# A change to a kernel

A Trainium2 kernel in raw Bass. Each change is traced through the code before it is run; then its result is given, and at the end why.

## The inputs

From the reference program:

~~~python
kernel_name = 'mk_adj_preln_d4_adj_r2_f03cf6'
~~~

The reference program's inputs, by name, type and shape:

~~~text
x: float32 [4096, 128]
adj: float32 [4096, 4096]
L0_gnn_W: float32 [128, 128]
L0_gnn_b: float32 [128]
L1_gnn_W: float32 [128, 128]
L1_gnn_b: float32 [128]
L2_gnn_weight: float32 [128, 128]
L2_gnn_a_l: float32 [128]
L2_gnn_a_r: float32 [128]
L2_gnn_b: float32 [128]
L3_gnn_gat_W: float32 [3, 128, 128]
L3_gnn_gat_a: float32 [3, 256, 1]
L3_gnn_edge_Wih: float32 [384, 128]
L3_gnn_edge_Whh: float32 [384, 128]
L3_gnn_edge_bih: float32 [384]
L3_gnn_edge_bhh: float32 [384]
L3_gnn_node_Wih: float32 [384, 128]
L3_gnn_node_Whh: float32 [384, 128]
L3_gnn_node_bih: float32 [384]
L3_gnn_node_bhh: float32 [384]
~~~

## The kernel

This version passes the check below. Parts that the changes do not touch are left out, as marked.

~~~python
import itertools
from contextlib import ExitStack
import concourse.bass as bass
from concourse import mybir
from concourse.alu_op_type import AluOpType as ALU
ACT = mybir.ActivationFunctionType
AX = mybir.AxisListType
F32 = mybir.dt.float32
F32R = mybir.dt.float32r
BF16 = mybir.dt.bfloat16
I32 = mybir.dt.int32
FP8 = mybir.dt.float8e4
P = 128
N = 4096
T = N // P
W = 512
C = N // W
Q = W // P
G = T // Q
UNIT = Q * W
HEADS = 3
# ... lines 22 to 26 left out
WINDOWS = P // (3 * HEADS)
STEP = 120.0
LIFT = 78.0
VCOLS = 3 * HEADS * WINDOWS
ECOLS = 3 * 2 * HEADS + 1
EPAD = 32
WHOLE = 1
SCORES = 2 * HEADS
RING_EDGE = 6
RING_OUT = 4
MASKS = 4
ROWS_AHEAD = 2
MLOADS = 8
HIGHS = 3
# ... lines 41 to 47 left out
LN_STEPS = {"deg": 5, "agg0": 6, "agg1": 6, "gat": 11}
LN_ROOT = {"deg": 3, "agg0": 4, "agg1": 4, "gat": 9}
GAT_TAKEN = 5
# ... lines 51 to 57 stand in the diff
    if isinstance(c, int):
        return slice(step * c + off, step * c + off + size)
    return bass.ds(c * step + off, size)
class Steps:
    def __init__(self, eng, sem, k, c):
        self.eng, self.sem, self.k, self.base, self.n = eng, sem, k, c * k, 0
    def inc(self, instruction):
        self.n += 1
        instruction.then_inc(self.sem, 1)
    def link(self, instruction):
        self.inc(instruction)
        self.eng.wait_ge(self.sem, self.base + self.n)
    def done(self):
        assert self.n == self.k, (self.sem, self.n)
def block_rows(g, first=0, end=2 * Q):
# ... lines 73 to 80 stand in the diff
    with ExitStack() as ctx:
        def sb(name, shape, dt=F32):
            return ctx.enter_context(nc.sbuf_tensor(name, shape, dt))
        def sem(name):
            return ctx.enter_context(nc.semaphore(name))
# ... lines 86 to 135 left out
        e6 = sb("e6", [P, T * SCORES])
# ... lines 137 to 141 left out
        wconst = sb("wconst", [P, 2 * WINDOWS])
        inv32 = sb("inv32", [P, 1])
        shift = sb("shift", [P, HEADS * WINDOWS])
# ... lines 145 to 153 left out
        degp = reg4[:, 512:512 + 2 * T]
# ... lines 155 to 173 left out
        made = [plus_minus(work, b) for b in range(MASKS - 1)] + [plus_minus(temps, 3)]
        sums_sb = hn[:, :]
        signs = [b[:, 0:UNIT // 4] for b in (hT, outT)]
        SPLIT = (Q - WHOLE) * W
        def edge_hi(n):
            first = (MASKS - 1) * UNIT // 2 + (n % HIGHS) * SPLIT
            return a_hi[:, first:first + SPLIT]
        kept = [plus_minus(ring[:, RING_OUT * UNIT:G * UNIT], b) for b in range(MLOADS)]
        VB = Q * HEADS * WINDOWS
        dsum, dok, dwin = (hn[:, i * VB:(i + 1) * VB] for i in range(3))
# ... lines 184 to 189 stand in the diff
            b = n % GROUPS
            size = HEADS * W
            if b < 5:
# ... lines 193 to 211 left out
        s_rows = [sem(f"row_half_loaded{i}") for i in range(G)]
# ... lines 213 to 216 left out
        s_degd, s_dega, s_degs = sem("degree_half_dve"), sem("degree_half_act"), sem("degree_steps")
        s_degr = sem("degree_root")
        NODE = ("deg", "agg0", "agg1", "gat")
        s_ln, s_root, s_hturn, s_hT, s_proj, s_pkeep = (
            {p: sem(f"{p}_{what}") for p in NODE}
# ... lines 222 to 227 left out
        PASSES = ("agg0", "agg1", "gat", "edge", "norm", "out")
        s_mm = {p: sem(f"{p}_unit_multiplied") for p in PASSES}
        s_sum, s_turn = ({p: sem(f"{p}_{what}") for p in ("agg1", "edge", "norm")}
# ... lines 231 to 233 left out
        s_gmm = s_mm["gat"]
        s_hkept = sem("gat_h_kept")
        s_fix = {p: sem(f"{p}_diagonal_cleared") for p in ("edge", "out")}
# ... lines 237 to 239 left out
        s_stored = [sem(f"masks_stored{b}") for b in range(MASKS)]
        s_mload = [sem(f"masks_loaded{b}") for b in range(MLOADS)]
        s_ee, s_prep, s_ptop, s_vexp = sem("edge_steps"), sem("prep_steps"), sem("prep_top"), sem("prep_exp")
# ... lines 243 to 250 left out
        s_src, s_gm, s_ga, s_gv, s_ct, s_res = ({p: sem(f"{p}_{what}") for p in ("edge", "out")}
# ... lines 252 to 256 left out
        SLOTS = {"agg0": G, "agg1": G, "gat": G, "edge": RING_EDGE, "out": RING_OUT}
        arrival, landed = {}, [0] * G
        for p in SLOTS:
# ... lines 260 to 269 stand in the diff
        def loaded(p, c, g):
            n = c * G + g
            return s_unit[n % SLOTS[p]], arrival[p, n]
        def ring_at(p, g, off=0, size=UNIT, c=0):
            slot = (c * G + g) % SLOTS[p]
            return slice(slot * UNIT + off, slot * UNIT + off + size)
        def unit_read(p, n):
            return (s_y, (n + 1) * Q) if p == "out" else (s_mm[p], n + 1)
# ... lines 278 to 280 left out
        block = ctx.enter_context(nc.Block())
        @block.sync
        def _(sp):
            sp.dma_start(x[:, :].rearrange("p (t f) -> p t f", f=P),
                         x_d.rearrange("(t p) f -> p t f", p=P)).then_inc(s_xin, 16)
            for dst, src in ((cols, col_d), (rows, row_d), (wts, w_d), (diag, diag_d)):
                sp.dma_start(dst[:, :], src).then_inc(s_const, 16)
# ... lines 288 to 294 stand in the diff
                t, slot = g * Q + i // 2, STREAM.index(("row", g, i)) % G
                sp.dma_start(ring[:, slot * UNIT:(slot + 1) * UNIT],
                             rows_d[t * P:(t + 1) * P, i % 2 * UNIT:(i % 2 + 1) * UNIT]).then_inc(s_rows[i], 16)
            def load_unit(g, c):
                n, slot = c * G + g, STREAM.index(("unit", g, c)) % G
                sp.dma_start(ring[:, slot * UNIT:(slot + 1) * UNIT],
                             cols_d[n * P:(n + 1) * P, :]).then_inc(s_unit[slot], 16)
            for n, (kind, g, i) in enumerate(STREAM):
                if n >= G:
                    given_back(n % G, STREAM[n - G])
# ... lines 305 to 308 left out
                if n == 2 * G:
                    sp.dma_start(gru[:, :], gru_d).then_inc(s_gru, 16)
            user = {block_slot(G - 1, c)[0]: ("agg0", block_unit(G - 1, c)) for c in range(C)}
            def load(p, n):
                slot = n % SLOTS[p]
                sp.wait_ge(*unit_read(*user[slot]))
                user[slot] = (p, n)
                sp.dma_start(ring[:, slot * UNIT:(slot + 1) * UNIT],
                             cols_d[n * P:(n + 1) * P, :]).then_inc(s_unit[slot], 16)
            def store_masks(n):
# ... lines 319 to 331 stand in the diff
                    load(p, n)
            for n in range(RING_EDGE):
                load("edge", n)
            for n in range(C * G):
                store_masks(n)
                if n + RING_EDGE < C * G:
# ... lines 338 to 344 stand in the diff
            def spread(first_row, c, dst):
                return sp.dma_start(dst.rearrange("p (k i) -> p k i", k=HEADS),
                                    lines_d[first_row:first_row + HEADS, c * W:(c + 1) * W].unsqueeze(0)
                                    .to_broadcast([P, HEADS, W]))
            def load_guards(c):
                sp.wait_ge(s_line, 16 * (c + 1))
                if c > 1:
                    sp.wait_ge(s_clamp, (c - 1) * T)
                    sp.wait_ge(s_relu, (c - 1) * T)
                spread(0, c, guards_at(c)).then_inc(s_guards[c % 2], 16)
            def load_dens(c):
                if c:
                    sp.wait_ge(s_nk, HEADS * c)
# ... lines 358 to 364 stand in the diff
            for n in range(RING_OUT, C * G):
                load("out", n)
                if n % G == 6:
# ... lines 368 to 371 left out
        @block.gpsimd
        def _(pool):
# ... lines 374 to 378 left out
        @block.scalar
        def _(act):
# ... lines 381 to 383 left out
            def project_keep(p, c):
                act.wait_ge(s_proj[p], c + 1)
                if p == "agg0":
                    act.activation(reg3[:, at(c, W, 0, W)], bank[c][:, :], ACT.Identity,
                                   bias=cols[:, 0:1]).then_inc(s_pkeep[p], 1)
                else:
# ... lines 390 to 402 stand in the diff
                act.activation(d[:, 3:5, :], d[:, 1:3, :], ACT.Sqrt).then_inc(s_degr, 1)
            def support_hT(c):
                act.wait_ge(s_hturn["deg"], c + 1)
# ... lines 406 to 408 left out
            def support_keep(c):
                act.wait_ge(s_proj["deg"], c + 1)
                act.activation(reg3[:, c * W:(c + 1) * W], bank[7][:, :], ACT.Copy).then_inc(s_pkeep["deg"], 1)
            root("deg", 0)
            for c in range(C):
                if c == Q:
# ... lines 415 to 425 stand in the diff
            def layer_hT(c):
                act.wait_ge(s_hturn["agg0"], c + 1)
                act.wait_ge(s_proj["deg"] if c == 0 else s_proj["agg0"], c if c else C)
# ... lines 429 to 442 left out
            def exponentials(first, end):
                act.wait_ge(s_pkeep["agg1"], end // Q)
                v = elr[:, 2 * first:2 * end].rearrange("p (t h) -> p h t", h=2)
                tiles_ = slice(first, end)
                act.activation(el02[:, tiles_], v[:, 0, :], ACT.Exp, scale=SLOPE).then_inc(s_e02, 1)
                act.activation(er02[:, tiles_], v[:, 1, :], ACT.Copy, scale=SLOPE).then_inc(s_e02, 1)
                act.activation(er08[:, tiles_], v[:, 1, :], ACT.Copy, scale=1 - SLOPE).then_inc(s_e02, 1)
            for p in ("agg1",):
# ... lines 451 to 455 left out
                def keep_sum(p, c):
                    act.wait_ge(s_mm[p], c * G)
# ... lines 458 to 461 left out
                    act.activation(outT[:, :], bank[(c - 1) % 2][:, :], ACT.Copy).then_inc(s_sum[p], 1)
                for c in range(C):
                    for g in range(G):
# ... lines 465 to 475 left out
                        if g >= 4 or c:
                            act.wait_ge(s_mm[p], c * G + (g - 3))
                        elif g == 0:
                            act.wait_ge(s_dega, T)
                        act.activation(a_hi[:, (g % 4) * UNIT:(g % 4 + 1) * UNIT],
                                       ring[:, ring_at(p, g)], ACT.Copy).then_inc(s_ahi[p], 1)
# ... lines 482 to 484 left out
            def store_hT(c):
                act.wait_ge(s_hturn["gat"], c)
                act.activation(reg2[:, at(c, W, -W, W)], bank[3][:, :], ACT.Copy).then_inc(s_hT["gat"], 1)
# ... lines 488 to 490 left out
            for c in range(C):
                for g in range(G):
# ... lines 493 to 513 left out
                    else:
                        act.wait_ge(s_mm["agg1"], G * C - 3 + n)
# ... lines 516 to 520 left out
                    act.activation(gunit(n)[:, 0:2 * W], gunit(n)[:, 0:2 * W], ACT.Exp).then_inc(s_gexp, 1)
                    act.wait_ge(s_grelu, 2 * (n + 1))
                    for q in (2, 3):
                        m, y = g * Q + q, gunit(n)[:, q * W:(q + 1) * W]
                        act.activation(y, y, ACT.Exp, bias=er02[:, m:m + 1]).then_inc(s_gexp, 1)
# ... lines 526 to 537 left out
            def high_parts(n):
                c, g = n // G, n % G
                if n == 0:
                    act.wait_ge(s_mm["gat"], G * C)
                    act.wait_ge(s_gy, G * C)
                if c == 0:
                    act.wait_ge(s_hkept, g + 1)
                    act.activation(h_hi[:, g * W:(g + 1) * W], reg1[:, g * W:(g + 1) * W],
                                   ACT.Copy).then_inc(s_hhi, 1)
                if n >= HIGHS:
                    act.wait_ge(s_mm["edge"], n - HIGHS + 1)
                act.activation(edge_hi(n), ring[:, ring_at("edge", g, WHOLE * W, SPLIT, c=c)],
                               ACT.Copy).then_inc(s_ehi, 1)
# ... lines 551 to 558 left out
            def keep_edge(c):
                act.wait_ge(s_mm["edge"], c * G)
# ... lines 561 to 564 left out
                act.activation(sums_sb, bank[(c - 1) % 2][:, :], ACT.Copy).then_inc(s_sum["edge"], 1)
                if c > 1:
                    act.wait_ge(s_gm["edge"], c - 1)
                act.activation(e_temps[0], bank[2 + (c - 1) % 2][:, :], ACT.Copy).then_inc(s_src["edge"], 1)
            def gates(p, c):
                gr, gz = (e_temps if p == "edge" else n_temps)[1:3]
                b = 4 * PARTS.index(p)
                act.wait_ge(s_gm[p], c)
                if c > 1:
                    act.wait_ge(s_gv[p], (c - 1) * CELL_STEPS)
                act.activation(gr, bank[5][:, :], ACT.Tanh, bias=gb[:, b:b + 1], scale=0.5)
                act.activation(gz, bank[6][:, :], ACT.Tanh, bias=gb[:, b + 1:b + 2], scale=0.5).then_inc(s_ga[p], 1)
# ... lines 577 to 580 left out
            for c in range(C):
                for g in range(G):
# ... lines 583 to 591 left out
                    if c and g == 7:
                        gates("edge", c)
                    if n + 2 < C * G:
# ... lines 595 to 606 stand in the diff
                if c > 1:
                    act.wait_ge(s_turn["norm"], c - 1)
                act.activation(outT[0:VCOLS, :], bank[(c - 1) % 2][0:VCOLS, :], ACT.Copy).then_inc(s_sum["norm"], 1)
            def guards(c):
                act.wait_ge(s_ne, (c - 1) * NORM_STEPS + NORM_EXP)
                act.activation(gd[:, 5 * Q * HEADS:6 * Q * HEADS], gd[:, 4 * Q * HEADS:5 * Q * HEADS],
                               ACT.Exp).then_inc(s_nexp, 1)
            def guard_rows(c):
# ... lines 615 to 617 left out
                act.activation(linebuf[:, :], bank[3 if c < C else 0][0:SCORES, :], ACT.Copy).then_inc(s_nrow, 1)
# ... lines 619 to 625 left out
            def keep_edge_support(c):
# ... lines 627 to 629 left out
                act.activation(n_temps[0], bank[0][:, :], ACT.Copy, scale=1.0 / HEADS).then_inc(s_src["out"], 1)
# ... lines 631 to 634 left out
            def first_clamps(n):
# ... lines 636 to 640 left out
                elif n >= 5:
                    act.wait_ge(s_mm["norm"], G * C)
# ... lines 643 to 647 left out
            for c in range(C):
                for t in range(T):
# ... lines 650 to 666 left out
                    act.activation(tiles(n), tiles(n), ACT.Exp, scale=-1.0).then_inc(s_exp, 1)
# ... lines 668 to 673 left out
        def _(dve):
# ... lines 675 to 689 left out
            def constants():
                dve.wait_ge(s_const, 16 * 4)
                for cell in range(2):
                    bi, bh = 9 + 6 * cell, 12 + 6 * cell
                    dve.tensor_tensor(gb[:, 4 * cell:4 * cell + 2], cols[:, bi:bi + 2], cols[:, bh:bh + 2], ALU.add)
                    dve.tensor_copy(gb[:, 4 * cell + 2:4 * cell + 3], cols[:, bi + 2:bi + 3])
                    last = dve.tensor_copy(gb[:, 4 * cell + 3:4 * cell + 4], cols[:, bh + 2:bh + 3])
                s = Steps(dve, s_gb, 1, 0)
                s.link(last)
                s.done()
                gb_v = gb[:, :].rearrange("p (c g) -> p c g", g=4)[:, :, 0:2]
                s = Steps(dve, s_dw, 2, 0)
                s.inc(dve.tensor_scalar(gb_v, gb_v, 0.5, None, ALU.mult))
                dve.wait_ge(s_pw, 1)
                dve.tensor_copy(wlr[:, :], bank[1][:, 0:2])
                dve.tensor_copy(wel[:, :], bank[1][:, 0:1].to_broadcast([P, P]))
                dve.tensor_copy(wa[:, :].rearrange("p (h k) -> p h k", h=2),
                                bank[1][:, 2:2 + SCORES].rearrange("p (k h) -> p h k", h=2))
                s.inc(dve.tensor_copy(b2all[:, :], bank[0][:, 0:P]))
                s.done()
            def per_tile(ap):
                return ap.rearrange("p (q f) -> p q f", q=Q)
            def norm_in(s, c):
# ... lines 713 to 719 left out
                s.inc(dve.tensor_scalar(rstd[:, 0:Q], mv[:, 1:2 * Q:2], EPS, None, ALU.add))
            def norm_out(s, p, c, cc, dst=hn):
                dve.wait_ge(s_root[p], cc)
                s.link(dve.reciprocal(rstd[:, 2 * Q:3 * Q], rstd[:, Q:2 * Q]))
                for q in range(Q):
                    last = dve.tensor_scalar(dst[:, q * P:(q + 1) * P], x[:, at(c, W, q * P, P)],
                                             mv[:, 2 * q:2 * q + 1], rstd[:, 2 * Q + q:2 * Q + q + 1],
                                             ALU.subtract, ALU.mult)
                return last
            dve.wait_ge(s_xin, 16)
            def row_sum(t):
                slot = row_slot(t, 0)
                dve.wait_ge(s_rows[2 * (t % Q)], 16 * (t // Q + 1))
                dve.tensor_reduce(degp[:, 2 * t:2 * t + 1], ring[:, slot * UNIT:(slot + 1) * UNIT],
# ... lines 734 to 741 stand in the diff
                both = deg[:, :].rearrange("p (s t) -> p s t", t=T)[:, :, tiles_]
                s.link(dve.tensor_tensor(d[0], parts[:, 0, tiles_], parts[:, 1, tiles_], ALU.add))
                s.link(dve.tensor_scalar(d[0], d[0], 1.0, None, ALU.add))
                dve.tensor_scalar(d[2], d[0], 1.0e-30, None, ALU.max)
                s.inc(dve.scalar_tensor_tensor(d[1], d[0], 0.0, d[0], ALU.is_equal, ALU.add))
                dve.wait_ge(s_degr, g + 1)
                s.link(dve.reciprocal(both[:, 5:7, :], both[:, 3:5, :]))
                dve.scalar_tensor_tensor(dinv0[:, tiles_], d[0], 0.0, both[:, 5, :], ALU.not_equal, ALU.mult)
                s.link(dve.scalar_tensor_tensor(dinv1[:, tiles_], d[0], 0.0, both[:, 6, :], ALU.is_gt, ALU.mult))
                s.done()
                dve.wait_ge(s_pkeep["deg"], g + 1)
                dve.tensor_tensor(per_tile(reg1[:, g * W:(g + 1) * W]), per_tile(reg3[:, g * W:(g + 1) * W]),
                                  spread(dinv0[:, tiles_], P), ALU.mult).then_inc(s_scale["agg0"], 1)
            for c in range(C):
                s = Steps(dve, s_ln["deg"], LN_STEPS["deg"], c)
                norm_in(s, c)
                if c:
# ... lines 759 to 771 stand in the diff
            def layer_stats(c):
                dve.wait_ge(s_pkeep["agg0"], c + 1)
                dve.bn_stats(bnst[:, 6 * c:6 * c + 6], reg3[:, c * W:(c + 1) * W]).then_inc(s_bnstat, 1)
            for c in range(C):
                s = Steps(dve, s_ln["agg0"], LN_STEPS["agg0"], c)
                dve.wait_ge(s_mm["agg0"], block_unit(G - 1, c) + 1)
                for q in range(Q):
                    xq = x[:, c * W + q * P:c * W + (q + 1) * P]
                    last = dve.scalar_tensor_tensor(xq, bank[c][:, q * P:(q + 1) * P],
                                                    dinv0[:, c * Q + q:c * Q + q + 1], xq, ALU.mult, ALU.add)
# ... lines 782 to 787 left out
                s.inc(norm_out(s, "agg0", c, c + 1, layer_hn(c)))
# ... lines 789 to 791 left out
            def scale(g):
                s = Steps(dve, s_scale["agg1"], 3, g)
                dve.wait_ge(s_bnturn, g + 1)
                s.link(dve.tensor_tensor(per_tile(hn[:, :]), per_tile(bank[2][:, :]),
                                         spread(dinv1[:, g * Q:(g + 1) * Q], P), ALU.mult))
                s.link(dve.tensor_copy(s_hi[:, g * W:(g + 1) * W], hn[:, :]))
                s.link(dve.tensor_tensor(s_lo[:, g * W:(g + 1) * W], hn[:, :],
                                        s_hi[:, g * W:(g + 1) * W].bitcast(F32), ALU.subtract))
                s.done()
            def bn_norm(g):
                if g:
                    dve.wait_ge(s_bnturn, g)
                dve.tensor_scalar(outT[:, :], reg3[:, g * W:(g + 1) * W], bnmv[:, 0:1], bnmv[:, 5:6],
                                  ALU.subtract, ALU.mult).then_inc(s_bnnorm, 1)
            def agg_nodes_in(p, c, s):
                dinv = dinv1
                dve.wait_ge(s_turn[p], c)
                for q in range(Q):
                    xq = x[:, at(c, W, q * P - W, P)]
                    last = dve.scalar_tensor_tensor(xq, bank[2][:, q * P:(q + 1) * P], dinv[:, at(c, Q, q - Q, 1)],
                                                    xq, ALU.mult, ALU.add)
# ... lines 813 to 826 left out
            for p in ("agg1",):
                for c in range(C):
# ... lines 829 to 831 left out
                    for g in range(G):
# ... lines 833 to 846 left out
                        dve.tensor_tensor(a_lo[:, ring_at(p, g)], ring[:, ring_at(p, g)],
                                          a_hi[:, (g % 4) * UNIT:(g % 4 + 1) * UNIT].bitcast(F32),
                                          ALU.subtract).then_inc(s_alo[p], 1)
            spv, smv = (a.rearrange("p (t e) -> p t e", e=EPAD) for a in (sp_all, sm_all))
            def clear_tables():
                dve.wait_ge(s_mm["agg1"], G * C)
# ... lines 853 to 855 left out
            def gat_nodes_in(c, s):
                e = el02[:, at(c, Q, -Q, Q)]
                dve.wait_ge(s_mm["gat"], c * G)
# ... lines 859 to 901 left out
            def gat_max(n):
# ... lines 903 to 908 left out
                else:
                    dve.wait_ge(s_mm["agg1"], G * C - 3 + n)
# ... lines 911 to 917 left out
            for c in range(C):
                s = Steps(dve, s_ln["gat"], LN_STEPS["gat"], c - 1)
                for g in range(G):
# ... lines 921 to 942 left out
                    dve.scalar_tensor_tensor(y, y, 0.0, gunit(n), ALU.not_equal, ALU.mult).then_inc(s_gy, 1)
# ... lines 944 to 954 left out
            def masks(n):
                b = n % MASKS
                if n >= MASKS:
                    dve.wait_ge(s_mm["edge"], n - MASKS + 1)
                    dve.wait_ge(s_stored[b], 16 * (n // MASKS))
# ... lines 960 to 969 left out
            def low_parts(n):
                c, g = n // G, n % G
                if c == 0:
                    dve.wait_ge(s_hhi, g + 1)
                    dve.tensor_tensor(h_lo[:, g * W:(g + 1) * W], reg1[:, g * W:(g + 1) * W],
                                      h_hi[:, g * W:(g + 1) * W].bitcast(F32), ALU.subtract).then_inc(s_hlo, 1)
                dve.wait_ge(s_ehi, n + 1)
                rest = ring_at("edge", g, WHOLE * W, SPLIT, c=c)
                dve.tensor_tensor(a_lo[:, rest], ring[:, rest], edge_hi(n).bitcast(F32),
                                  ALU.subtract).then_inc(s_elo, 1)
# ... lines 980 to 998 left out
            def cell_end(p, c, s):
# ... lines 1000 to 1003 left out
                if c > 1:
                    dve.wait_ge(s_ct[p], c - 1)
                s.inc(dve.scalar_tensor_tensor(cells, gr, 0.5, gn, ALU.mult, ALU.add))
                s.done()
            def result(p, c):
                dve.wait_ge(s_ct[p], c)
                if p == "out" and c > 1:
                    dve.wait_ge(s_store, (c - 1) * 16)
                for q in range(Q):
                    xq = x[:, at(c, W, q * P - W, P)]
                    dst = xq if p == "edge" else res[:, q * P:(q + 1) * P]
                    last = dve.scalar_tensor_tensor(dst, bank[5][:, q * P:(q + 1) * P],
                                                    diag[:, at(c, Q, q - Q, 1)], xq, ALU.mult, ALU.add)
# ... lines 1017 to 1020 left out
            s = Steps(dve, s_ln["gat"], LN_STEPS["gat"], C - 1)
# ... lines 1022 to 1026 left out
            for c in range(C):
                if c > 1:
                    s = Steps(dve, s_gv["edge"], CELL_STEPS, c - 2)
# ... lines 1030 to 1044 left out
                        masks(n + 2)
                    clear(n + 3)
            s = Steps(dve, s_gv["edge"], CELL_STEPS, C - 2)
            cell_in("edge", C - 1, s)
# ... lines 1049 to 1055 stand in the diff
            s.inc(dve.tensor_reduce(top[:, HEADS:HEADS + 1], cnt[:, :], AX.X, ALU.max))
            dve.wait_ge(s_ptop, 1)
            H4 = HEADS + 1
            s.link(dve.tensor_reduce(top[0:H4, 4:5], bank[2][0:H4, 0:P], AX.X, ALU.max))
            s.inc(dve.tensor_scalar(top[0:H4, 8:8 + H4], ident[0:H4, 0:H4], top[0:H4, 4:5], None, ALU.mult))
            dve.wait_ge(s_ptop, 2)
            dve.tensor_scalar(flag[0:1, 0:1], bank[2][0:1, P + HEADS:P + H4], 0.0, None, ALU.is_gt).then_inc(s_flag, 1)
            s.link(dve.tensor_scalar(top[:, 12:12 + HEADS], bank[2][:, P:P + HEADS], ROUND, None, ALU.add))
            s.link(dve.tensor_scalar(c0[:, 0:HEADS], top[:, 12:12 + HEADS], ROUND, 1.0, ALU.subtract, ALU.add))
            s.link(dve.tensor_scalar(c0[:, HEADS:2 * HEADS], c0[:, 0:HEADS], -1.0, None, ALU.mult))
            s.link(dve.tensor_scalar(c0[:, 2 * HEADS:3 * HEADS], c0[:, 0:HEADS], -(STEP * WINDOWS + LIFT), None, ALU.add))
            for k in range(HEADS):
                last = dve.tensor_scalar(shift[:, k * WINDOWS:(k + 1) * WINDOWS], wconst[:, 0:WINDOWS],
                                         c0[:, HEADS + k:HEADS + k + 1], None, ALU.add)
            s.link(last)
            for k, ne in enumerate((ne0, ne1)):
                dve.tensor_scalar(ne[:, :].unsqueeze(2),
                                  e6[:, :].rearrange("p (t e) -> p t e", e=SCORES)[:, :, k:k + 1],
                                  -1.0, None, ALU.mult)
            ev = e6[:, :].rearrange("p (t e) -> p t e", e=SCORES)
            dve.tensor_tensor(d_e[:, :].rearrange("p (t e) -> p t e", e=HEADS), ev[:, :, 0:HEADS],
                              ev[:, :, HEADS:SCORES], ALU.subtract)
# ... lines 1078 to 1107 stand in the diff
            cell_end("edge", C, s)
            def norm_nodes_in(c, s):
                def g_at(i):
                    return gd[:, i * Q * HEADS:(i + 1) * Q * HEADS]
                def win(a):
                    return a.rearrange("p (n b) -> p n b", b=WINDOWS)
                dve.wait_ge(s_turn["norm"], c)
                vv = bank[2 if c < C else 0][:, 0:Q * VCOLS].rearrange("p (t v) -> p t v", v=VCOLS)
                dv = dsum.rearrange("p (t v) -> p t v", v=KW)
                s.link(dve.tensor_scalar(dv, vv[:, :, 2 * KW:3 * KW], 1 / MASK_VALUE, None, ALU.mult))
                for part in (1, 0):
                    s.link(dve.scalar_tensor_tensor(dv, vv[:, :, part * KW:(part + 1) * KW], 1 / MASK_VALUE, dv,
                                                    ALU.mult, ALU.add))
                s.link(dve.tensor_scalar(dok, dsum, WINDOW_MIN, None, ALU.is_ge))
                s.link(dve.tensor_tensor(win(dwin), win(dok), spread(wconst[:, WINDOWS:2 * WINDOWS], Q * HEADS, 1), ALU.mult))
                s.link(dve.tensor_reduce(g_at(0), win(dwin), AX.X, ALU.max))
                s.link(dve.tensor_tensor(win(dsel), win(dwin), spread(g_at(0), WINDOWS), ALU.is_equal))
                s.link(dve.tensor_tensor(dsel, dsel, dok, ALU.mult))
                s.link(dve.tensor_tensor(dsel, dsel, dsum, ALU.mult))
                s.link(dve.tensor_reduce(g_at(1), win(dsel), AX.X, ALU.add))
                s.link(dve.tensor_scalar(g_at(2), g_at(0), STEP, None, ALU.mult))
                g2 = g_at(2).rearrange("p (t k) -> p t k", k=HEADS)
                s.link(dve.tensor_tensor(g2, g2, spread(c0[:, 2 * HEADS:3 * HEADS], Q, 1), ALU.add))
                s.link(dve.tensor_scalar(g_at(3), g_at(1).bitcast(I32), LN2 / 2 ** 23, 0.1 - 127 * LN2,
                                         ALU.mult, ALU.add))
                s.link(dve.tensor_tensor(g_at(6), g_at(2), g_at(3), ALU.add))
                s.inc(dve.tensor_tensor(g_at(4), g_at(2), g_at(6), ALU.subtract))
            def norm_nodes_out(c, s):
# ... lines 1136 to 1138 left out
                s.link(dve.tensor_tensor(g_at(0), g_at(1), g_at(5), ALU.mult))
# ... lines 1140 to 1143 left out
                dve.tensor_copy(nv[:, :, 0:HEADS], g_at(6).rearrange("p (t k) -> p t k", k=HEADS))
                s.inc(dve.reciprocal(nv[:, :, HEADS:SCORES], g_at(0).rearrange("p (t k) -> p t k", k=HEADS)))
                s.done()
# ... lines 1147 to 1153 stand in the diff
            def take_chunk(c):
                dve.wait_ge(s_used, c * T)
                dve.wait_ge(s_dens, 16 * c)
                if c > 1:
                    dve.wait_ge(s_es, c - 1)
                for k in range(HEADS):
                    dve.tensor_tensor(nk[:, k * W:(k + 1) * W], bank[1 + k][:, :],
                                      rden[:, k * W:(k + 1) * W], ALU.mult).then_inc(s_nk, 1)
            def clamps(n, negatives):
# ... lines 1163 to 1167 left out
                elif n >= 5:
                    dve.wait_ge(s_mm["norm"], G * C)
                s = Steps(dve, s_slow, SLOW_STEPS, n)
                if negatives:
                    if n == 0:
                        dve.wait_ge(s_mm["norm"], G * C)
# ... lines 1174 to 1179 left out
                for k in range(0 if negatives else on_act(t), HEADS):
                    arg = guard(c, k)
                    if negatives:
                        s.link(dve.scalar_tensor_tensor(slow, nmask, d_e[:, t * HEADS + k:t * HEADS + k + 1],
                                                        arg, ALU.mult, ALU.add))
                        arg = slow
                    last = dve.tensor_scalar(tiles(n)[:, k * W:(k + 1) * W], arg,
                                             e6[:, t * SCORES + k:t * SCORES + k + 1], 0.0, ALU.subtract, ALU.max)
# ... lines 1188 to 1190 left out
            def out_pass(negatives):
                for n in range(AHEAD):
                    clamps(n, negatives)
                for c in range(C):
                    s = Steps(dve, s_gv["out"], CELL_STEPS, c - 1)
                    for t in range(T):
# ... lines 1197 to 1206 left out
                        dve.tensor_tensor(tv, tv, spread(ring[:, ring_at("out", g, q * W, W)], HEADS, 1),
                                          ALU.mult).then_inc(s_y, 1)
# ... lines 1209 to 1232 left out
        def _(pe):
# ... lines 1234 to 1277 left out
            def support(c):
                pe.wait_ge(s_ln["deg"], (c + 1) * LN_STEPS["deg"])
                if c:
                    pe.wait_ge(s_hT["deg"], c)
                turn(bank[6], hn).then_inc(s_hturn["deg"], 1)
                pe.wait_ge(s_hT["deg"], c + 1)
                if c:
                    pe.wait_ge(s_pkeep["deg"], c)
                for q in range(Q):
                    o = bank[7][:, q * P:(q + 1) * P]
                    pe.matmul(o, ones[0:1, :], rows[0:1, 0:P], start=True, stop=False)
                    last = pe.matmul(o, hT[:, q * P:(q + 1) * P], w0t, start=False, stop=True)
                last.then_inc(s_proj["deg"], 1)
            def block(g, c):
                pe.wait_ge(s_scale["agg0"], g + 1)
                slot, count = block_slot(g, c)
                pe.wait_ge(s_unit[slot], count)
                for q in range(Q):
                    for i in range(Q):
                        o, t = bank[c][:, i * P:(i + 1) * P], g * Q + q
                        first = slot * UNIT + q * W + i * P
                        last = pe.matmul(o, ring[:, first:first + P],
# ... lines 1300 to 1306 left out
                last.then_inc(s_mm["agg0"], 1)
            def layer_turn(c):
                pe.wait_ge(s_ln["agg0"], (c + 1) * LN_STEPS["agg0"])
                turn(bank[c], layer_hn(c)).then_inc(s_hturn["agg0"], 1)
# ... lines 1311 to 1317 stand in the diff
                    if g == 0 and c == 0:
                        pe.wait_ge(s_dw, 2)
                    if g == 0 and c == 6:
                        pe.wait_ge(s_hT["deg"], C)
# ... lines 1322 to 1327 stand in the diff
                        layer_turn(c - 2)
            layer_project(C - 3)
            layer_turn(C - 2)
# ... lines 1331 to 1333 left out
            def turn_sum(p, c, m=P):
                pe.wait_ge(s_sum[p], c)
                if p == "norm":
# ... lines 1337 to 1341 left out
                turn(bank[0 if p == "norm" and c == C else 2], outT, m).then_inc(s_turn[p], 1)
# ... lines 1343 to 1348 left out
            for p in ("agg1",):
# ... lines 1350 to 1356 left out
                for c in range(C):
                    acc = bank[c % 2]
                    for g in range(G):
# ... lines 1360 to 1380 left out
                        last.then_inc(s_mm[p], 1)
# ... lines 1382 to 1420 left out
            def edge_unit(n):
# ... lines 1422 to 1440 left out
                for q in range(Q):
                    t = g * Q + q
                    part, tile = ring_at("edge", g, q * W, W, c=c), slice(t * P, (t + 1) * P)
# ... lines 1444 to 1452 left out
                last.then_inc(s_mm["edge"], 1)
# ... lines 1454 to 1461 left out
            def gates(p, c):
                pe.wait_ge(s_src[p], c)
                if c > 1:
                    pe.wait_ge(s_res[p], c - 1)
                if p == "edge":
                    pe.wait_ge(s_ee, c * EDGE_STEPS)
                src, h, cell = (e_temps if p == "edge" else n_temps)[0], reg2[:, at(c, W, -W, W)], PARTS.index(p)
                for gate, b in ((0, 5), (1, 6)):
                    pe.matmul(bank[b][:, :], gate_w(cell, 0, gate), src, start=True, stop=False)
                    pe.matmul(bank[b][:, :], gate_w(cell, 1, gate), h, start=False, stop=True)
                pe.matmul(bank[7][:, :], gate_w(cell, 1, 2), h, start=True, stop=True)
                pe.matmul(bank[4][:, :], gate_w(cell, 0, 2), src, start=True, stop=True).then_inc(s_gm[p], 1)
            def turn_cells(p, c):
                pe.wait_ge(s_gv[p], c * CELL_STEPS)
                turn(bank[5], (e_temps if p == "edge" else n_temps)[5]).then_inc(s_ct[p], 1)
            for c in range(C):
                for g in range(G):
# ... lines 1479 to 1487 left out
                    if c and g == 4:
                        gates("edge", c)
            turn_cells("edge", C - 1)
            turn_edge(C)
            pe.wait_ge(s_prep, 1)
            pe.wait_ge(s_src["edge"], C)
            pe.transpose(bank[2][0:HEADS + 1, 0:P], top[:, 0:HEADS + 1], ident[:, :]).then_inc(s_ptop, 1)
            pe.wait_ge(s_prep, 3)
            pe.matmul(bank[2][:, P:P + HEADS + 1], ones[0:HEADS + 1, :], top[0:HEADS + 1, 8:9 + HEADS],
                      start=True, stop=True).then_inc(s_ptop, 1)
            gates("edge", C)
# ... lines 1499 to 1506 left out
            for c in range(C):
                if c > 1:
                    pe.wait_ge(s_sum["norm"], c - 1)
                else:
                    pe.wait_ge(s_sum["edge"], C)
# ... lines 1512 to 1527 stand in the diff
                    if c and g == 6:
                        turn_rows(c)
            def heads(c):
# ... lines 1531 to 1533 left out
                else:
                    pe.wait_ge(s_sum["norm"], C)
# ... lines 1536 to 1539 left out
            for c in range(C):
                for g in range(G):
                    for q in range(Q):
                        t = g * Q + q
                        h = reg1[:, t * P:(t + 1) * P]
                        for k in range(HEADS):
                            if t == 0 and c:
                                pe.wait_ge(s_nk, HEADS * (c - 1) + k + 1)
                            if t == 0 and c == 0 and k == 0:
                                pe.wait_ge(s_sum["norm"], C)
# ... lines 1550 to 1556 left out
                    if c == 0 and g == 0:
                        turn_sum("norm", C, VCOLS)
# ... lines 1559 to 1562 left out
                    if c and g == 2:
                        gates("out", c)
# ... lines 1565 to 1567 left out
            gates("out", C)
# ... lines 1569 to 1609 left out
~~~

## The check

Each version is built for the chip and then run in the instruction-level simulator with its race detector on. The run must end, and the outputs must be finite and agree with the reference within bounds. A version can fail by a data race, a semaphore race, a deadlock, NaN or inf, wrong values, a read of memory that it has not written, or a refusal by the build. The simulator fills memory that was never written with NaN and refuses most reads of bytes that still belong to an earlier tile.

## Change 1, to the kernel above

~~~diff
--- before.py
+++ after.py
@@ -51,7 +51,7 @@
 U_STEPS = 7
 EDGE_STEPS = 4
 NORM_STEPS, NORM_SUMS, NORM_EXP = 18, 3, 15
-PREP_HEAD, PREP_SIGN, PREP_PARTS = 9, 8, 2
+PREP_HEAD, PREP_PARTS, PREP_STEPS, PREP_ACT = 9, 2, 10, 8
 SLOW_STEPS = 2 * HEADS
 CELL_A, CELL_STEPS = 3, 6
 def at(c, step, off, size):
@@ -73,8 +73,8 @@
     return [("row", g, i) for i in range(first, end)]
 def block_units(g):
     return [("unit", g, c) for c in range(C)]
-STREAM = block_rows(0) + block_rows(1)
-for block in range(G - 3):
+STREAM = block_rows(0) + block_units(0)[:Q] + block_rows(1) + block_units(0)[Q:] + block_rows(2)
+for block in range(1, G - 3):
     STREAM += block_units(block) + block_rows(block + 2)
 STREAM += block_units(G - 3) + block_rows(G - 1, 0, Q) + block_units(G - 2) + block_rows(G - 1, Q) + block_units(G - 1)
 def build(nc, x_d, rows_d, cols_d, diag_d, w_d, gru_d, col_d, row_d, masks_d, lines_d, out_d):
@@ -184,6 +184,14 @@
         dsel = hT[:, 0:VB]
         VT = T * HEADS * WINDOWS
         vtmp = [work[:, i * VT:(i + 1) * VT] for i in range(3)]
+        KW = HEADS * WINDOWS
+        TP = T // PREP_PARTS
+        def vparts(sign):
+            half = VT // PREP_PARTS
+            return [a[:, sign * half:(sign + 1) * half] for a in vtmp]
+        def vtable(sign, part, piece):
+            return (vp, vm)[sign].rearrange("p (t v) -> p t v", v=VCOLS)[:, part * TP:(part + 1) * TP,
+                                                                        piece * KW:(piece + 1) * KW]
         vp = reg3[:, 0:T * VCOLS // 2].bitcast(BF16)
         vm = reg3[:, N // 2:N // 2 + T * VCOLS // 2].bitcast(BF16)
         def tiles(n):
@@ -260,10 +268,19 @@
             for n in range(C * G):
                 landed[n % SLOTS[p]] += 16
                 arrival[p, n] = landed[n % SLOTS[p]]
+        def mask_load(n):
+            if n < MLOADS:
+                return n % MASKS, 16 * (n // MASKS + 1)
+            b = n % MLOADS
+            return b, 16 * (n // MLOADS + (2 if b < MASKS else 0))
         def block_unit(g, c):
             return g * C + c
         def row_slot(t, half):
             return STREAM.index(("row", t // Q, 2 * (t % Q) + half)) % G
+        def row_summed(t, half):
+            if t < Q:
+                return s_dega, 2 * t + half + 1
+            return (s_dega, t + Q + 1) if half else (s_degd, t - Q + 1)
         def block_slot(g, c):
             n = STREAM.index(("unit", g, c))
             return n % G, 16 * sum(kind == "unit" for kind, _, _ in STREAM[n % G:n + 1:G])
@@ -288,7 +305,7 @@
             def given_back(slot, last):
                 kind, g, i = last
                 if kind == "row":
-                    sp.wait_ge(s_dega if i % 2 else s_degd, g * Q + i // 2 + 1)
+                    sp.wait_ge(*row_summed(g * Q + i // 2, i % 2))
                 else:
                     sp.wait_ge(s_mm["agg0"], block_unit(g, i) + 1)
             def load_row(g, i):
@@ -319,13 +336,15 @@
                 sp.wait_ge(s_made, n + 1)
                 sp.dma_start(masks_d[n * P:(n + 1) * P, :], made[n % MASKS][2]).then_inc(s_stored[n % MASKS], 16)
             def load_masks(n):
-                b = n % MLOADS
-                if n >= MLOADS:
+                b, _ = mask_load(n)
+                if n < MASKS:
+                    sp.wait_ge(s_mm["edge"], C * G)
+                elif n < MLOADS + MASKS:
+                    sp.wait_ge(s_mm["norm"], n - MASKS + 1)
+                elif n < 2 * MLOADS:
+                    sp.wait_ge(s_ct["edge"], C)
+                else:
                     sp.wait_ge(s_mm["norm"], n - MLOADS + 1)
-                elif b < MLOADS // 2:
-                    sp.wait_ge(s_mm["edge"], C * G)
-                else:
-                    sp.wait_ge(s_ct["edge"], C)
                 sp.dma_start(kept[b][2], masks_d[n * P:(n + 1) * P, :]).then_inc(s_mload[b], 16)
             for p in ("agg1", "gat"):
                 for n in range(C * G):
@@ -338,7 +357,7 @@
                     load("edge", n + RING_EDGE)
             for b in range(MASKS):
                 sp.wait_ge(s_stored[b], 16 * (C * G // MASKS))
-            for n in range(MLOADS // 2):
+            for n in range(MASKS):
                 load_masks(n)
             for n in range(RING_OUT):
                 load("out", n)
@@ -358,7 +377,7 @@
                 else:
                     sp.wait_ge(s_mm["norm"], G * C)
                 spread(HEADS, c, rden).then_inc(s_dens, 16)
-            for n in range(MLOADS // 2, C * G):
+            for n in range(MASKS, C * G):
                 load_masks(n)
             load_guards(0)
             load_guards(1)
@@ -390,13 +409,14 @@
                     act.activation(xw[:, at(c, Q, 0, Q), 0:P], bank[4][:, :].rearrange("p (q f) -> p q f", q=Q), ACT.Copy)
                     act.activation(reg4[:, at(c, W, 0, W)], bank[5][:, :], ACT.Copy,
                                    scale=1 - SLOPE).then_inc(s_pkeep_act, 1)
-            def row_sum(t):
-                act.wait_ge(s_rows[2 * (t % Q) + 1], 16 * (t // Q + 1))
-                if t:
-                    act.wait_ge(s_dega, t)
-                slot = row_slot(t, 1)
+            def row_sum(t, half=1):
+                act.wait_ge(s_rows[2 * (t % Q) + half], 16 * (t // Q + 1))
+                _, count = row_summed(t, half)
+                if count > 1:
+                    act.wait_ge(s_dega, count - 1)
+                slot = row_slot(t, half)
                 act.activation(work[:, 0:UNIT], ring[:, slot * UNIT:(slot + 1) * UNIT], ACT.Copy,
-                               accum_out=degp[:, 2 * t + 1:2 * t + 2]).then_inc(s_dega, 1)
+                               accum_out=degp[:, 2 * t + half:2 * t + half + 1]).then_inc(s_dega, 1)
             def degree_root(g):
                 act.wait_ge(s_degs, g * DEG_STEPS + DEG_ROOT)
                 d = deg[:, :].rearrange("p (s t) -> p s t", t=T)[:, :, g * Q:(g + 1) * Q]
@@ -415,11 +435,12 @@
                     degree_root(0)
                 if c + 1 < C:
                     root("deg", c + 1)
-                row_sum(c)
+                if c < Q:
+                    row_sum(c, 0)
+                    row_sum(c, 1)
                 support_hT(c)
                 support_keep(c)
-            degree_root(1)
-            for g in range(2, G):
+            for g in range(1, G):
                 for q in range(Q):
                     row_sum(g * Q + q)
                 degree_root(g)
@@ -595,12 +616,18 @@
                         sign_of(n + 2)
             candidate("edge", C - 1)
             keep_edge(C)
-            for i in range(2 * PREP_PARTS):
-                act.wait_ge(s_prep, PREP_HEAD + i * PREP_SIGN + 2)
-                act.activation(vtmp[1][:, 0:VT // PREP_PARTS], vtmp[1][:, 0:VT // PREP_PARTS],
-                               ACT.Exp).then_inc(s_vexp, 1)
-                if i == 1:
-                    gates("edge", C)
+            for part in range(PREP_PARTS):
+                first = PREP_HEAD + part * PREP_STEPS
+                for sign in range(2):
+                    act.wait_ge(s_prep, first + 3 + sign)
+                    _, capped, _ = vparts(sign)
+                    act.activation(capped, capped, ACT.Exp).then_inc(s_vexp, 1)
+                for piece, sign in itertools.product(range(3), range(2)):
+                    act.wait_ge(s_prep, first + 5 + 2 * piece + sign)
+                    _, _, rest = vparts(sign)
+                    act.activation(vtable(sign, part, piece), rest.rearrange("p (t v) -> p t v", v=KW),
+                                   ACT.Copy).then_inc(s_vexp, 1)
+            gates("edge", C)
             candidate("edge", C)
             def keep_norm(c):
                 act.wait_ge(s_mm["norm"], c * G)
@@ -734,8 +761,8 @@
                                   AX.X, ALU.add).then_inc(s_degd, 1)
             def degrees(g):
                 s = Steps(dve, s_degs, DEG_STEPS, g)
-                dve.wait_ge(s_degd, (g + 1) * Q)
-                dve.wait_ge(s_dega, (g + 1) * Q)
+                for half in range(2):
+                    dve.wait_ge(*row_summed((g + 1) * Q - 1, half))
                 tiles_ = slice(g * Q, (g + 1) * Q)
                 parts = degp[:, :].rearrange("p (t h) -> p h t", h=2)
                 d = [deg[:, i * T + g * Q:i * T + (g + 1) * Q] for i in range(5)]
@@ -759,13 +786,10 @@
                     dve.wait_ge(s_hturn["deg"], c)
                 s.inc(norm_out(s, "deg", c, c + 1))
                 s.done()
-                row_sum(c)
-                if c == 0:
-                    constants()
                 if c == Q:
                     degrees(0)
-            degrees(1)
-            for g in range(2, G):
+            constants()
+            for g in range(1, G):
                 for q in range(Q):
                     row_sum(g * Q + q)
                 degrees(g)
@@ -1049,7 +1073,7 @@
             cell_end("edge", C - 1, s)
             result("edge", C - 1)
             edge_nodes(C)
-            s = Steps(dve, s_prep, PREP_HEAD + 2 * PREP_PARTS * PREP_SIGN, 0)
+            s = Steps(dve, s_prep, PREP_HEAD + PREP_PARTS * PREP_STEPS, 0)
             dve.wait_ge(s_ee, C * EDGE_STEPS)
             dve.tensor_reduce(top[:, 0:HEADS], e6[:, :].rearrange("p (t h k) -> p k t h", h=2, k=HEADS),
                               AX.XY, ALU.max)
@@ -1078,30 +1102,31 @@
             dve.wait_ge(s_mm["edge"], G * C)
             for b in range(MASKS):
                 dve.wait_ge(s_stored[b], 16 * (C * G // MASKS))
-            KW = HEADS * WINDOWS
             s.link(dve.memset(top[:, 16:17], 0.0))
-            for part, sign in itertools.product(range(PREP_PARTS), range(2)):
-                v = (vp, vm)[sign]
-                span = slice(part * T // PREP_PARTS, (part + 1) * T // PREP_PARTS)
-                mine = [a[:, 0:VT // PREP_PARTS] for a in vtmp]
-                TP = T // PREP_PARTS
-                e_v = e6[:, :].rearrange("p (t h k) -> p t h k", h=2, k=HEADS)
-                arg, capped, rest = (a.rearrange("p (t v) -> p t v", v=KW) for a in mine)
-                parts = [v.rearrange("p (t v) -> p t v", v=VCOLS)[:, span, i * KW:(i + 1) * KW] for i in range(3)]
-                for k in range(HEADS):
-                    last = dve.tensor_tensor(arg[:, :, k * WINDOWS:(k + 1) * WINDOWS],
-                                             e_v[:, span, sign, k:k + 1].to_broadcast([P, TP, WINDOWS]),
-                                             shift[:, k * WINDOWS:(k + 1) * WINDOWS].unsqueeze(1)
-                                             .to_broadcast([P, TP, WINDOWS]), ALU.add)
-                s.link(last)
-                s.inc(dve.tensor_scalar(mine[1], mine[0], LIFT, None, ALU.min))
-                dve.wait_ge(s_vexp, 2 * part + sign + 1)
-                s.link(dve.scalar_tensor_tensor(mine[2], mine[0], LIFT, mine[1], ALU.is_le, ALU.mult))
-                s.link(dve.tensor_copy(parts[0], rest))
-                s.link(dve.tensor_tensor(rest, rest, parts[0], ALU.subtract))
-                s.link(dve.tensor_copy(parts[1], rest))
-                s.link(dve.tensor_tensor(rest, rest, parts[1], ALU.subtract))
-                s.link(dve.tensor_copy(parts[2], rest))
+            e_v = e6[:, :].rearrange("p (t h k) -> p t h k", h=2, k=HEADS)
+            for part in range(PREP_PARTS):
+                span = slice(part * TP, (part + 1) * TP)
+                first = PREP_HEAD + part * PREP_STEPS
+                for sign in range(2):
+                    arg = vparts(sign)[0].rearrange("p (t v) -> p t v", v=KW)
+                    for k in range(HEADS):
+                        last = dve.tensor_tensor(arg[:, :, k * WINDOWS:(k + 1) * WINDOWS],
+                                                 e_v[:, span, sign, k:k + 1].to_broadcast([P, TP, WINDOWS]),
+                                                 shift[:, k * WINDOWS:(k + 1) * WINDOWS].unsqueeze(1)
+                                                 .to_broadcast([P, TP, WINDOWS]), ALU.add)
+                    s.inc(last)
+                for sign in range(2):
+                    arg, capped, _ = vparts(sign)
+                    dve.wait_ge(s_prep, first + 1 + sign)
+                    s.inc(dve.tensor_scalar(capped, arg, LIFT, None, ALU.min))
+                for sign in range(2):
+                    arg, capped, rest = vparts(sign)
+                    dve.wait_ge(s_vexp, part * PREP_ACT + 1 + sign)
+                    s.inc(dve.scalar_tensor_tensor(rest, arg, LIFT, capped, ALU.is_le, ALU.mult))
+                for piece, sign in itertools.product(range(2), range(2)):
+                    rest = vparts(sign)[2].rearrange("p (t v) -> p t v", v=KW)
+                    dve.wait_ge(s_vexp, part * PREP_ACT + 3 + 2 * piece + sign)
+                    s.inc(dve.tensor_tensor(rest, rest, vtable(sign, part, piece), ALU.subtract))
             s.done()
             s = Steps(dve, s_gv["edge"], CELL_STEPS, C - 1)
             cell_in("edge", C, s)
@@ -1147,7 +1172,7 @@
             for c in range(1, C):
                 s = Steps(dve, s_ne, NORM_STEPS, c - 1)
                 norm_nodes_in(c, s)
-                if c == 1:
+                if c == 2:
                     result("edge", C)
                 norm_nodes_out(c, s)
             negative = dve.value_load(flag[0:1, 0:1], min_val=0, max_val=1)
@@ -1311,7 +1336,7 @@
             def layer_project(c):
                 pe.wait_ge(s_hT["agg0"], c + 1)
                 pe.matmul(bank[c][:, :], w1t, hT[:, :], start=True, stop=True).then_inc(s_proj["agg0"], 1)
-            for c in range(C):
+            for c in range(Q + 1):
                 support(c)
             for g in range(G):
                 for c in range(C):
@@ -1322,6 +1347,8 @@
                     if g == 0 and c == 7:
                         pe.wait_ge(s_pkeep["deg"], C)
                     block(g, c)
+                    if g == 0 and Q + 1 + c < C:
+                        support(Q + 1 + c)
                     if g == G - 1 and c > 2:
                         layer_project(c - 3)
                     if g == G - 1 and c > 1:
@@ -1512,16 +1539,17 @@
                 for g in range(G):
                     n = c * G + g
                     if c == 0 and g % (G // PREP_PARTS) == 0:
-                        pe.wait_ge(s_prep, PREP_HEAD + (g // (G // PREP_PARTS) + 1) * 2 * PREP_SIGN)
-                    pe.wait_ge(s_mload[n % MLOADS], 16 * (n // MLOADS + 1))
+                        pe.wait_ge(s_vexp, (g // (G // PREP_PARTS) + 1) * PREP_ACT)
+                    b, count = mask_load(n)
+                    pe.wait_ge(s_mload[b], count)
                     for q in range(Q):
                         t = g * Q + q
-                        for table, mask in ((vp, kept[n % MLOADS][0]), (vm, kept[n % MLOADS][1])):
+                        for table, mask in ((vp, kept[b][0]), (vm, kept[b][1])):
                             last = pe.matmul(bank[c % 2][0:VCOLS, :], table[:, t * VCOLS:(t + 1) * VCOLS],
                                              mask[:, q * W:(q + 1) * W], start=t == 0 and table is vp,
                                              stop=t == T - 1 and table is vm)
                     last.then_inc(s_mm["norm"], 1)
-                    if c == 0 and g == 3:
+                    if c == 1 and g == 0:
                         turn_cells("edge", C)
                     if c and g == 0:
                         turn_sum("norm", c, VCOLS)
~~~

### Trace

1. Hunks, in order.
 - Constants: `PREP_SIGN` goes; `PREP_STEPS=10` and `PREP_ACT=8` come in.
 - `STREAM`: the unit loads of block 0 are split around `block_rows(1)`.
 - Helpers `vparts`, `vtable`, `mask_load`, `row_summed`; `KW` and `TP` are hoisted.
 - SP: `given_back` uses `row_summed`; `load_masks` gets new gates; the early mask loads are `MASKS`=4.
 - ACT: `row_sum(t, half)` does both halves for t<4; `degree_root(1)` moves into the loop; the prep phase has exponentials and copies, counted on `s_vexp`.
 - DVE: no `row_sum` in the deg loop; `constants()` moves from c==0 to after the loop; `degrees` waits through `row_summed`; prep is regrouped; `result("edge", C)` moves from c==1 to c==2.
 - PE: supports 0..4 come first, then 5..7 between blocks; norm waits on `s_vexp` and `mask_load`; `turn_cells("edge", C)` moves to c==1, g==0.

2. Stream slots (G=8, Q=4). Rows(0) are n=0..7. Units (0,0..3) are n=8..11 in slots 0..3. Rows(1) are n=12..19 in slots 4,5,6,7,0,1,2,3. Units (0,4..7) are n=20..23 in slots 4..7. Rows(2) are n=24..31. Could two loads on one `s_rows[i]` be in flight at once? Row (1,i) is n=12+i, and SP has already passed `given_back` for row (0,i) at n=8+i, whose sum waited for its arrival. Row (2,i) at n=24+i follows the return of row (1,i) at n=20+i. No overlap. Each slot still gets one unit of block 0, so the `block_slot` counts hold.

3. Row sums. For t<4 ACT increments `s_dega` as 2t+half+1, giving 1..8. For t≥4 half 1 gives t+5, so t=4 gives 9 and t=31 gives 36. DVE's t=4 gives `s_degd` 1. ACT waits for count-1 before it overwrites `work`. `degrees(0)` waits for 7 and 8. These agree. The later `act.wait_ge(s_dega, T)` asks only for 32 of 36, but `degree_root(7)` on ACT waits for `s_degs`, and `degrees(7)` waited for 36 first, so that use is covered.

4. PE order at the start: `for c in range(Q + 1): support(c)` runs supports 0..4. Each holds one `turn(bank[6], hn).then_inc(s_hturn["deg"], 1)`, so `s_hturn["deg"]` reaches 5. Next is g=0, c=0: `if g == 0 and c == 0: pe.wait_ge(s_dw, 2)`, then `block(0, 0)`, and only then `support(5)`.

5. Who raises `s_dw`? Inside `constants()`, `s = Steps(dve, s_dw, 2, 0)` with two `s.inc` calls and `s.done()` makes exactly 2. The first increment is on the scaling of `gb_v`, the second on the copy into `b2all` from bank 0. The wait on PE guards exactly those reads of banks 0 and 1, since block (0,0) overwrites bank 0.

6. Where does DVE call `constants()` now? The line sits at the level of `for c in range(C):`, after the loop's last statement `degrees(0)`. So all eight trips come first. Inside each trip stands `if c: dve.wait_ge(s_hturn["deg"], c)`, before `norm_out` overwrites `hn`.

7. DVE trips by hand.
 - c=0: no turn wait; `s_ln["deg"]` reaches 5; PE turns support 0.
 - c=1..3: waits for 1..3, met by supports 0..2. ACT provides `root("deg", c + 1)`, `support_hT` and `support_keep`.
 - c=4: waits for 4, met by support 3. `degrees(0)` then needs `s_degr` from ACT's `degree_root(0)`, issued at ACT's c==4, and `s_pkeep["deg"]` ≥ 1, given long before. `s_scale["agg0"]` becomes 1.
 - c=5: waits for 5, met by support 4. `s_ln["deg"]` reaches 30.
 - c=6: waits for `s_hturn["deg"]` ≥ 6. That needs the turn of support 5.

8. Can support 5 run? It stands after `block(0, 0)` in PE's program, and PE is held at `s_dw` ≥ 2. `s_dw` needs `constants()`, which DVE reaches only after trips 6 and 7. DVE at c=6 waits for PE; PE at c=0 waits for DVE. The engines' waits are taken in their own instruction streams, and the later DVE instructions cannot pass the blocked wait. TensorE's reorder window, by the Trainium skill's TensorE page, only pulls LDWEIGHTS ahead; matmuls keep program order, so the turn of support 5 cannot slip forward.

9. Could another increment free `s_dw`? It would break the meaning of the guard, and no printed line raises it outside `constants()`; nothing in the diff adds one. Before the change, `constants()` ran at DVE's c==0 and all eight supports preceded the block loop, so neither half of the cycle existed. The cycle is independent of timing.

10. Other engines at that point: ACT finishes c=4, then waits in `support_hT(5)` for `s_hturn["deg"]` ≥ 6. SP reaches n=16, whose slot 0 belongs to unit (0,0), and waits for `s_mm["agg0"]` ≥ 1. Both are downstream of the same cycle.

11. Is there a race earlier? Supports use banks 6 and 7 only; `constants` would read banks 0 and 1, which PE has not overwritten. `hn` is protected by the turn wait. Nothing found before the stop.

12. Mask counts, briefly. Buffer 0 carries n=0, 4, 8, 16 with counts 16, 32, 48, 64; buffer 4 carries n=12, 20 with 16, 32. n=4 waits for norm ≥ 1, n=8 for norm ≥ 5, n=12 for `s_ct["edge"]` ≥ 8, n=16 for norm ≥ 9. `turn_cells("edge", C)` comes after unit 8 and before unit 12 is needed, so no cycle appears there.

13. Prep counts. Per part DVE makes 2+2+2+4 = 10 steps. ACT waits at first+3+sign for the caps, then at +5..+10 for the pieces, and makes 2+6 = 8 increments. DVE waits for `s_vexp` at part*8+1+sign and +3..+6. PE waits for 8 and 16. All consistent.

14. Weighing: the new mask and prep accounting closes. The cycle PE `s_dw` ≥ 2 → DVE `constants()` → DVE `s_hturn["deg"]` ≥ 6 → PE `support(5)` is certain on every schedule and comes early in the run. The forecast is a deadlock.

Verdict before the run: it deadlocks (chance of passing: 3 in 100).

### Result

The version deadlocked.

~~~text
DeadlockException: Deadlock detected!
simulate(): machine quiescent with 5 timeline(s) still parked — deadlock:
  Core 0: DVE waits for PE, PE waits for DVE.
  The program has branches, so an instruction said to be still to come may never run.
  Core 0: DVE is stuck at I-4452 (EventSemaphore, just before kernel.py:750): deg_h_turned (Sem137) is 5 and must be >= 6. PE I-14104 (Matmult, kernel.py:1261) would add 1, but comes 25 instructions after I-14078, where PE is stuck; 2 more instructions would add to it.
  Core 0: PE is stuck at I-14078 (EventSemaphore, just before kernel.py:1324): weights_kept (Sem124) is 0 and must be >= 2. DVE I-4487 (TensorScalarPtr, kernel.py:729) would add 1, but comes 28 instructions after I-4452, where DVE is stuck; 1 more instruction would add to it.
  Core 0: ACT is stuck at I-1196 (EventSemaphore, just before kernel.py:428): deg_h_turned (Sem137) is 5 and must be >= 6. PE I-14104 (Matmult, kernel.py:1261) would add 1, but comes 25 instructions after I-14078, where PE is stuck; 2 more instructions would add to it.
  Core 0: PL is stuck at I-21117 (EventSemaphore, just after kernel.py:396): barrier_Pool_Activation_PE_DVE_SP_gather (Sem96) is 0 and must be >= 4. ACT I-21108 (Drain, just after kernel.py:660) would add 1, but comes 1940 instructions after I-1196, where ACT is stuck; 3 more instructions would add to it.
  ... the rest is left out
~~~

## Trying a fix

Steps 6 to 8 found this fault: DVE waits for `deg_h_turned` 6 while it is 5, and PE waits for `weights_kept` 2 while it is 0. The repair here puts `constants()` before DVE's trip 6. The `c == Q` trip keeps it late, and ahead of `degrees(0)` as before.

~~~diff
--- before.py
+++ after.py
@@ -788,6 +788,6 @@
                 s.done()
                 if c == Q:
+                    constants()
                     degrees(0)
-            constants()
             for g in range(1, G):
                 for q in range(Q):
~~~

Supports 0 to 4 carry DVE through trips 4 and 5, so both `s_dw` increments and `s_scale["agg0"]` 1 arrive without `support(5)`. PE then runs `block(0, 0)` and `support(5)`, which frees trip 6; blocks 1 and 2 release supports 6 and 7. No count changes. The risk lies in left-out storage overlaps and in the later stream, mask and preparation changes, which the deadlock hid; the printed counts of these close. Chance of passing: 80 in 100.

The patched version passed the check.

The pass confirms that the order which stopped DVE and PE is gone; the patched version was not run on a chip. The patch cures the fault: no wait is removed, and the split supports, streams and masks stay. It gives up placing `constants()` after the whole `deg` loop. Any trip from 0 to 5 would precede the blocked wait. The mask and preparation hunks passed only together with the rest, so none is proven alone.

## Why change 1 failed

The deciding rule comes from the code and the message: neither engine can reach the instruction that would release the other. The Trainium skill's "Debugging Trainium Hangs" names unsatisfiable semaphore waits as a usual cause of kernel hangs. A chip would therefore be expected to hang too (not run).

The trace in hindsight. The forecast was right, and step 8 decided it. The message bears out that step and step 10's account of ACT; step 10's account of SP is not in the printed part of the message. Step 9's claim about other increments covers printed lines, and the message counts two instructions still to come that would add to the semaphore and names the first as DVE's, which matches the two in `constants()`. The failing run stopped before the mask and prep accounting of steps 12 and 13; the patched version keeps those lines and passes.

To carry over. When a one-time setup call or the wait for it moves, count the increments that the waiting engine issues before that wait against those that the other engine must receive before it reaches the call. The first count must be at least the second.
